# A change to a kernel

A Trainium2 kernel in Tile. Each change is traced through the code before it is run; then its result is given, and at the end why.

## The inputs

From the reference program:

~~~python
kernel_name = 'mk_conv_preact_d2_conv_nchw48_bc757a'
def setup_inputs(seed: int = 0):
    np.random.seed(seed)
    _w = jnp.asarray
    def _rec_inputs():
        import jax
        import jax.numpy as jnp
        _gk = jax.random.key(seed)
        x = -0.0004039 + 1 * jax.random.normal(jax.random.fold_in(_gk, 1), (32, 48, 64, 128), jnp.float32)
        return x
    x = _rec_inputs()
    def _L0_conv_setup():
        import jax, jax.numpy as jnp
        import numpy as np
        B, C, H, W = (32, 48, 64, 128)
        K = 5
        def _conv1d(x, w, b):
            y = jax.lax.conv_general_dilated(x, w, window_strides=(1,), padding=[(2, 2)], dimension_numbers=('NCH', 'OIH', 'NCH'))
            return y + b[None, :, None]
        key = jax.random.key(seed)
        ks = jax.random.split(key, 7)
        s = 0.02
        return {'x': jax.random.normal(ks[0], (B, C, H, W), dtype=jnp.float32), 'down_w': jax.random.normal(ks[1], (C, C, K), dtype=jnp.float32) * s, 'down_b': jax.random.normal(ks[2], (C,), dtype=jnp.float32) * s, 'right_w': jax.random.normal(ks[3], (C, C, K), dtype=jnp.float32) * s, 'right_b': jax.random.normal(ks[4], (C,), dtype=jnp.float32) * s, 'left_w': jax.random.normal(ks[5], (C, C, K), dtype=jnp.float32) * s, 'left_b': jax.random.normal(ks[6], (C,), dtype=jnp.float32) * s}
    _L0_conv_all = _L0_conv_setup()
    _L0_conv_in = {k: v for k, v in _L0_conv_all.items() if k in ('down_w', 'down_b', 'right_w', 'right_b', 'left_w', 'left_b', )}
    del _L0_conv_all
    def _L1_conv_setup():
        import jax, jax.numpy as jnp
        import numpy as np
        B, C, H, W = (32, 48, 64, 128)
        K = 5
        def _conv1d(x, w, b):
            y = jax.lax.conv_general_dilated(x, w, window_strides=(1,), padding=[(2, 2)], dimension_numbers=('NCH', 'OIH', 'NCH'))
            return y + b[None, :, None]
        key = jax.random.key(seed)
        ks = jax.random.split(key, 7)
        s = 0.02
        return {'x': jax.random.normal(ks[0], (B, C, H, W), dtype=jnp.float32), 'down_w': jax.random.normal(ks[1], (C, C, K), dtype=jnp.float32) * s, 'down_b': jax.random.normal(ks[2], (C,), dtype=jnp.float32) * s, 'right_w': jax.random.normal(ks[3], (C, C, K), dtype=jnp.float32) * s, 'right_b': jax.random.normal(ks[4], (C,), dtype=jnp.float32) * s, 'left_w': jax.random.normal(ks[5], (C, C, K), dtype=jnp.float32) * s, 'left_b': jax.random.normal(ks[6], (C,), dtype=jnp.float32) * s}
    _L1_conv_all = _L1_conv_setup()
    _L1_conv_in = {k: v for k, v in _L1_conv_all.items() if k in ('down_w', 'down_b', 'right_w', 'right_b', 'left_w', 'left_b', )}
    del _L1_conv_all
    return {
        "x": x,
        "L0_conv_down_w": _L0_conv_in["down_w"],
        "L0_conv_down_b": _L0_conv_in["down_b"],
        "L0_conv_right_w": _L0_conv_in["right_w"],
        "L0_conv_right_b": _L0_conv_in["right_b"],
        "L0_conv_left_w": _L0_conv_in["left_w"],
        "L0_conv_left_b": _L0_conv_in["left_b"],
        "L1_conv_down_w": _L1_conv_in["down_w"],
        "L1_conv_down_b": _L1_conv_in["down_b"],
        "L1_conv_right_w": _L1_conv_in["right_w"],
        "L1_conv_right_b": _L1_conv_in["right_b"],
        "L1_conv_left_w": _L1_conv_in["left_w"],
        "L1_conv_left_b": _L1_conv_in["left_b"],
    }
~~~

## The kernel

This version passes the check below.

~~~python
from contextlib import ExitStack
import concourse.bass as bass
import concourse.tile as tile
from concourse import mybir
from concourse._compat import with_exitstack
F32 = mybir.dt.float32
AF = mybir.ActivationFunctionType
ALU = mybir.AluOpType
C = 48
ODD = 64
P = ODD + C
TAPS = 5
GROUPS = 16
GN_EPS = 1e-5
G = 4
LANES = 2
NX = 2
DOWN, RIGHT, LEFT = range(3)
SIDES = (slice(0, C), slice(ODD, ODD + C))
@with_exitstack
def kernel_body(
    ctx: ExitStack,
    tc: tile.TileContext,
    x: bass.AP,
    w: bass.AP,
    bias: bass.AP,
    mask: bass.AP,
    out: bass.AP,
):
    nc = tc.nc
    B, _, H, W = x.shape
    HP, WP = H // 2, W // 2
    NCHAINS = B // G
    SEG = 512
    NSEG = HP * W // SEG
    cpool = ctx.enter_context(tc.tile_pool(name="cpool", bufs=1))
    carry_pool = ctx.enter_context(tc.tile_pool(name="carry", bufs=2))
    stat_pool = ctx.enter_context(tc.tile_pool(name="stat", bufs=2))
    dram = ctx.enter_context(tc.tile_pool(name="dram", bufs=1, space=bass.MemoryType.DRAM))
    ps_scan = ctx.enter_context(
        tc.tile_pool(name="ps_scan", bufs=3, space=bass.MemoryType.PSUM)
    )
    ps_stat = ctx.enter_context(
        tc.tile_pool(name="ps_stat", bufs=1, space=bass.MemoryType.PSUM)
    )
    w_sb = cpool.tile([P, 2, 3, 3, P], F32, tag="w_sb", name="w_sb")
    b_sb = cpool.tile([P, 2, 3], F32, tag="b_sb", name="b_sb")
    mask_sb = cpool.tile([P, P], F32, tag="mask_sb", name="mask_sb")
    xts = [
        [cpool.tile([P, HP, W], F32, tag=f"x{i}_{k}", name=f"x{i}_{k}") for k in range(NX)]
        for i in range(LANES)
    ]
    maps = [
        cpool.tile([P, G, WP, 2, HP], F32, tag=f"map{i}", name=f"map{i}")
        for i in range(LANES)
    ]
    lasts = [
        cpool.tile([P, G, WP], F32, tag=f"last{i}", name=f"last{i}") for i in range(LANES)
    ]
    mid = dram.tile([B, C, H, W], F32, tag="mid", name="mid")
    for i, t in enumerate(maps + [xt for lane in xts for xt in lane]):
        eng = nc.vector if i % 2 else nc.gpsimd
        eng.memset(t[32:64], 0.0)
    nc.scalar.dma_start(mask_sb, mask)
    nc.scalar.dma_start(b_sb, bias)
    nc.scalar.dma_start(w_sb, w)
    def rows(ap: bass.AP, b: int, side: int) -> bass.AP:
        return ap[b].rearrange("c (q r) w -> r c q w", r=2)[side]
    def load_x(lane: int, src: bass.AP, b: int) -> bass.AP:
        xt = xts[lane][b % G % NX]
        for side in range(2):
            nc.sync.dma_start(xt[SIDES[side]], rows(src, b, side))
        return xt
    def store_x(dst: bass.AP, b: int, xt: bass.AP):
        for side in range(2):
            nc.sync.dma_start(rows(dst, b, side), xt[SIDES[side]])
    def add_scan(lane: int, j: int, xt: bass.AP):
        nc.gpsimd.tensor_tensor(
            xt, xt, maps[lane][:, j].rearrange("c p r q -> c q (p r)"), ALU.add
        )
    def stats(xt: bass.AP, key: str):
        def small(n, name):
            return stat_pool.tile([P, n], F32, tag=name, name=f"{name}_{key}")
        st = stat_pool.tile([P, NSEG, 6], F32, tag="st", name=f"st_{key}")
        flat = xt.rearrange("c q w -> c (q w)")
        for s in range(NSEG):
            nc.vector.bn_stats(st[:, s, :], flat[:, bass.ts(s, SEG)])
        mv = small(2, "mv")
        nc.vector.bn_aggr(mv, st.rearrange("c s k -> c (s k)"))
        ps = ps_stat.tile([P, 2], F32, tag="ps_stat", name=f"ps_stat_{key}")
        nc.tensor.matmul(ps[:, 0:1], mask_sb, mv[:, 0:1], start=True, stop=True)
        mean = small(1, "mean")
        nc.vector.tensor_copy(mean, ps[:, 0:1])
        dev = small(1, "dev")
        nc.vector.tensor_sub(dev, mv[:, 0:1], mean)
        sq = small(1, "sq")
        nc.vector.scalar_tensor_tensor(sq, dev, dev, mv[:, 1:2], ALU.mult, ALU.add)
        nc.tensor.matmul(ps[:, 1:2], mask_sb, sq, start=True, stop=True)
        var = small(1, "var")
        nc.vector.tensor_scalar(var, ps[:, 1:2], GN_EPS, None, ALU.add)
        std = small(1, "std")
        nc.scalar.activation(std, var, AF.Sqrt)
        r0 = small(1, "r0")
        nc.vector.reciprocal(r0, std)
        t0 = small(1, "t0")
        nc.vector.scalar_tensor_tensor(t0, var, r0, r0, ALU.mult, ALU.mult)
        t1 = small(1, "t1")
        nc.vector.tensor_scalar(t1, t0, -0.5, 1.5, ALU.mult, ALU.add)
        scale = small(1, "scale")
        nc.vector.tensor_mul(scale, r0, t1)
        offset = small(1, "offset")
        nc.vector.scalar_tensor_tensor(offset, mean, -1.0, scale, ALU.mult, ALU.mult)
        return scale, offset
    def normalize(lane: int, j: int, xt: bass.AP, scale: bass.AP, offset: bass.AP):
        view = xt.rearrange("c q (p r) -> c p r q", r=2)
        for hs in range(2):
            hsl = SIDES[hs]
            nc.scalar.activation(
                maps[lane][SIDES[0], j, :, hs, :],
                view[hsl, :, 0, :],
                AF.Identity,
                bias=offset[hsl],
                scale=scale[hsl],
            )
            nc.gpsimd.tensor_scalar(
                maps[lane][SIDES[1], j, :, hs, :],
                view[hsl, :, 1, :],
                scale[hsl],
                offset[hsl],
                ALU.mult,
                ALU.add,
            )
    def step(lane: int, layer: int, way: int, key: str, prev, inp, dst):
        n = prev.shape[2]
        ps = ps_scan.tile([P, G, n], F32, tag=f"ps{lane}", name=f"ps_{key}")
        wt = w_sb[:, layer, way]
        nc.tensor.matmul(ps, wt[:, 1], prev, start=True, stop=False)
        nc.tensor.matmul(
            ps[:, :, 1:n], wt[:, 0], prev[:, :, 0 : n - 1], start=False, stop=False
        )
        nc.tensor.matmul(
            ps[:, :, 0 : n - 1], wt[:, 2], prev[:, :, 1:n], start=False, stop=True
        )
        nc.vector.scalar_tensor_tensor(
            dst, ps, b_sb[:, layer, way : way + 1], inp, ALU.add, ALU.add
        )
    def place(lane: int, h: int, carry: bass.AP):
        q, hs = divmod(h, 2)
        for ws in range(2):
            nc.scalar.copy(maps[lane][SIDES[hs], :, :, ws, q], carry[SIDES[ws]])
    def scan(lane: int, layer: int, key: str, early):
        m, last = maps[lane], lasts[lane]
        def row(h):
            return m[:, :, :, h % 2, h // 2]
        def col(v):
            return m[:, :, v // 2, v % 2, :]
        for h in range(1, H):
            dst = row(h) if h < H - 1 else last
            step(lane, layer, DOWN, f"{key}d{h}", row(h - 1), row(h), dst)
            yield
        place(lane, H - 1, last)
        prev = last
        for h in range(H - 2, -1, -1):
            carry = carry_pool.tile(
                [P, G, WP], F32, tag=f"carry{lane}", name=f"carry_{key}u{h}"
            )
            inp = row(h - 1) if h else last
            step(lane, layer, DOWN, f"{key}u{h}", prev, inp, carry)
            place(lane, h, carry)
            prev = carry
            yield
        for v in range(1, W):
            step(lane, layer, RIGHT, f"{key}r{v}", col(v - 1), col(v), col(v))
            yield
        for v in range(W - 2, -1, -1):
            if v == 24:
                early()
            step(lane, layer, LEFT, f"{key}l{v}", col(v + 1), col(v), col(v))
            yield
    def run_lane(lane: int):
        chains = list(range(lane, NCHAINS, LANES))
        for j in range(G):
            b = chains[0] * G + j
            xt = load_x(lane, x, b)
            normalize(lane, j, xt, *stats(xt, f"x{b}"))
            yield
        for ci, chain in enumerate(chains):
            b0 = chain * G
            for layer, (src, dst) in enumerate(((x, mid), (mid, out))):
                tiles = []
                def fetch():
                    tiles.append(load_x(lane, src, b0 + len(tiles)))
                def early():
                    for _ in range(NX):
                        fetch()
                yield from scan(lane, layer, f"{chain}L{layer}", early)
                for j in range(G):
                    xt, b = tiles[j], b0 + j
                    add_scan(lane, j, xt)
                    store_x(dst, b, xt)
                    yield
                    if layer == 0:
                        normalize(lane, j, xt, *stats(xt, f"m{b}"))
                    elif ci + 1 < len(chains):
                        nb = chains[ci + 1] * G + j
                        xt = load_x(lane, x, nb)
                        normalize(lane, j, xt, *stats(xt, f"x{nb}"))
                    if len(tiles) < G:
                        fetch()
                    yield
    lanes = [run_lane(i) for i in range(LANES)]
    while lanes:
        lanes = [lane for lane in lanes if next(lane, "end") != "end"]
_WAYS = ("down", "right", "left")
def _weights(np, inputs):
    w = np.zeros((P, 2, 3, 3, P), np.float32)
    b = np.zeros((P, 2, 3), np.float32)
    for layer in range(2):
        for way, name in enumerate(_WAYS):
            taps = np.asarray(inputs[f"L{layer}_conv_{name}_w"]).transpose(2, 1, 0)
            bias = np.asarray(inputs[f"L{layer}_conv_{name}_b"])
            for so in range(2):
                b[SIDES[so], layer, way] = bias
                for si in range(2):
                    for d in range(3):
                        k = 2 * (d - 1) + si - so + TAPS // 2
                        if 0 <= k < TAPS:
                            w[SIDES[si], layer, way, d, SIDES[so]] = taps[k]
    return w, b
def _group_mask(np):
    group = np.full(P, -1)
    for s in SIDES:
        group[s] = np.arange(C) // (C // GROUPS)
    same = (group[:, None] == group[None, :]) & (group[:, None] >= 0)
    return np.where(same, np.float32(GROUPS / (2 * C)), np.float32(0))
def kernel(**inputs):
    import numpy as np
    import concourse.bacc as bacc
    from concourse.bass_utils import run_bass_kernel_spmd
    x = np.ascontiguousarray(inputs["x"])
    w, b = _weights(np, inputs)
    arrays = {"in_x": x, "in_w": w, "in_b": b, "in_mask": _group_mask(np)}
    nc = bacc.Bacc("TRN2", target_bir_lowering=False, num_devices=1)
    args = [
        nc.dram_tensor(name, a.shape, mybir.dt.from_np(a.dtype), kind="ExternalInput").ap()
        for name, a in arrays.items()
    ]
    args.append(nc.dram_tensor("out_0", x.shape, F32, kind="ExternalOutput").ap())
    with tile.TileContext(nc) as tc:
        kernel_body(tc, *args)
    r = run_bass_kernel_spmd(nc, [arrays], core_ids=[0])
    return r.results[0]["out_0"]
~~~

## The check

Each version is built for the chip and then run in the instruction-level simulator with its race detector on. The run must end, and the outputs must be finite and agree with the reference within bounds. A version can fail by a data race, a semaphore race, a deadlock, NaN or inf, wrong values, a read of memory that it has not written, or a refusal by the build. The simulator fills memory that was never written with NaN and refuses most reads of bytes that still belong to an earlier tile. Tile gives a tile its slot at its first write; tiles of one tag take their slots in the order in which the code first writes them, while other ready work may be reordered; a deadlock over slots is found when the kernel is built.

## Change 1, to the kernel above

~~~diff
--- before.py
+++ after.py
@@ -12,11 +12,39 @@
 TAPS = 5
 GROUPS = 16
 GN_EPS = 1e-5
-G = 4
-LANES = 2
-NX = 2
+SIDES = (slice(0, C), slice(ODD, ODD + C))
+GB = 8
+HB = GB // 2
+E8 = 8
+FULL = 128
+NG = E8 * C // FULL
+SHIFT = 20
+CH = 2
+RB = 8
 DOWN, RIGHT, LEFT = range(3)
-SIDES = (slice(0, C), slice(ODD, ODD + C))
+LOADS = tuple(slice(a, b) for a, b in ((0, 4), (4, 12), (12, 20))) + tuple(
+    slice(a, min(a + 8, 64)) for a in range(20, 64, 8)
+)
+EARLY = 3
+PRODUCTS = (
+    (0, 0, 0),
+    (0, 1, 0),
+    (1, 0, 0),
+    (1, 1, 0),
+    (2, 0, -1),
+    (2, 1, 0),
+    (1, 2, 0),
+    (0, 2, 1),
+    (2, 2, 0),
+)
+def pieces():
+    for e in range(E8):
+        lo = C * e
+        while lo < C * (e + 1):
+            hi = min(C * (e + 1), (lo // FULL + 1) * FULL)
+            yield e, lo - C * e, hi - C * e, lo // FULL, lo % FULL
+            lo = hi
+PIECES = tuple(pieces())
 @with_exitstack
 def kernel_body(
     ctx: ExitStack,
@@ -29,188 +57,306 @@
 ):
     nc = tc.nc
     B, _, H, W = x.shape
-    HP, WP = H // 2, W // 2
-    NCHAINS = B // G
-    SEG = 512
-    NSEG = HP * W // SEG
+    HP = H // 2
+    NK = W // E8
+    N = NK * GB
+    ROW = NG * N
+    PAIR = W * GB
+    NGRP = B // GB
+    NCH = HP // CH
     cpool = ctx.enter_context(tc.tile_pool(name="cpool", bufs=1))
-    carry_pool = ctx.enter_context(tc.tile_pool(name="carry", bufs=2))
     stat_pool = ctx.enter_context(tc.tile_pool(name="stat", bufs=2))
     dram = ctx.enter_context(tc.tile_pool(name="dram", bufs=1, space=bass.MemoryType.DRAM))
-    ps_scan = ctx.enter_context(
-        tc.tile_pool(name="ps_scan", bufs=3, space=bass.MemoryType.PSUM)
+    ps_row = ctx.enter_context(
+        tc.tile_pool(name="ps_row", bufs=1, space=bass.MemoryType.PSUM)
+    )
+    ps_col = ctx.enter_context(
+        tc.tile_pool(name="ps_col", bufs=2, space=bass.MemoryType.PSUM)
     )
     ps_stat = ctx.enter_context(
         tc.tile_pool(name="ps_stat", bufs=1, space=bass.MemoryType.PSUM)
     )
-    w_sb = cpool.tile([P, 2, 3, 3, P], F32, tag="w_sb", name="w_sb")
-    b_sb = cpool.tile([P, 2, 3], F32, tag="b_sb", name="b_sb")
-    mask_sb = cpool.tile([P, P], F32, tag="mask_sb", name="mask_sb")
-    xts = [
-        [cpool.tile([P, HP, W], F32, tag=f"x{i}_{k}", name=f"x{i}_{k}") for k in range(NX)]
-        for i in range(LANES)
+    def const(shape, name):
+        return cpool.tile(shape, F32, tag=name, name=name)
+    arena = const([FULL, SHIFT * ROW + HP * PAIR], "arena")
+    wd = const([FULL, len(PRODUCTS), FULL], "wd")
+    wc = const([P, 2, 3, P], "wc")
+    bd = const([FULL, 2, NG], "bd")
+    bc = const([P, 2, 3], "bc")
+    mask_sb = const([P, P], "mask_sb")
+    maskp = const([P, NG, FULL], "maskp")
+    last = const([FULL, ROW], "last")
+    nats = [const([P, CH, PAIR], f"nat{i}") for i in range(2)]
+    perms = [const([P, CH, PAIR], f"perm{i}") for i in range(2)]
+    stages = [
+        [dram.tile([H, C, PAIR], F32, tag=f"{k}{g}", name=f"{k}{g}") for g in range(NGRP)]
+        for k in ("xin", "mid")
     ]
-    maps = [
-        cpool.tile([P, G, WP, 2, HP], F32, tag=f"map{i}", name=f"map{i}")
-        for i in range(LANES)
-    ]
-    lasts = [
-        cpool.tile([P, G, WP], F32, tag=f"last{i}", name=f"last{i}") for i in range(LANES)
-    ]
-    mid = dram.tile([B, C, H, W], F32, tag="mid", name="mid")
-    for i, t in enumerate(maps + [xt for lane in xts for xt in lane]):
-        eng = nc.vector if i % 2 else nc.gpsimd
-        eng.memset(t[32:64], 0.0)
+    rows = arena[:, 0 : H * ROW].rearrange("p (h o n) -> p h o n", h=H, o=NG)
+    cols = arena[0:P, SHIFT * ROW :].rearrange(
+        "p (q e k b) -> p q e k b", q=HP, e=E8, k=NK
+    )
+    nc.gpsimd.memset(arena[32:64], 0.0)
+    for t in nats + perms:
+        nc.vector.memset(t[32:64], 0.0)
+    nc.vector.memset(wd, 0.0)
     nc.scalar.dma_start(mask_sb, mask)
-    nc.scalar.dma_start(b_sb, bias)
-    nc.scalar.dma_start(w_sb, w)
-    def rows(ap: bass.AP, b: int, side: int) -> bass.AP:
-        return ap[b].rearrange("c (q r) w -> r c q w", r=2)[side]
-    def load_x(lane: int, src: bass.AP, b: int) -> bass.AP:
-        xt = xts[lane][b % G % NX]
-        for side in range(2):
-            nc.sync.dma_start(xt[SIDES[side]], rows(src, b, side))
-        return xt
-    def store_x(dst: bass.AP, b: int, xt: bass.AP):
-        for side in range(2):
-            nc.sync.dma_start(rows(dst, b, side), xt[SIDES[side]])
-    def add_scan(lane: int, j: int, xt: bass.AP):
-        nc.gpsimd.tensor_tensor(
-            xt, xt, maps[lane][:, j].rearrange("c p r q -> c q (p r)"), ALU.add
-        )
-    def stats(xt: bass.AP, key: str):
-        def small(n, name):
-            return stat_pool.tile([P, n], F32, tag=name, name=f"{name}_{key}")
-        st = stat_pool.tile([P, NSEG, 6], F32, tag="st", name=f"st_{key}")
-        flat = xt.rearrange("c q w -> c (q w)")
-        for s in range(NSEG):
-            nc.vector.bn_stats(st[:, s, :], flat[:, bass.ts(s, SEG)])
-        mv = small(2, "mv")
-        nc.vector.bn_aggr(mv, st.rearrange("c s k -> c (s k)"))
-        ps = ps_stat.tile([P, 2], F32, tag="ps_stat", name=f"ps_stat_{key}")
-        nc.tensor.matmul(ps[:, 0:1], mask_sb, mv[:, 0:1], start=True, stop=True)
-        mean = small(1, "mean")
-        nc.vector.tensor_copy(mean, ps[:, 0:1])
-        dev = small(1, "dev")
-        nc.vector.tensor_sub(dev, mv[:, 0:1], mean)
-        sq = small(1, "sq")
-        nc.vector.scalar_tensor_tensor(sq, dev, dev, mv[:, 1:2], ALU.mult, ALU.add)
-        nc.tensor.matmul(ps[:, 1:2], mask_sb, sq, start=True, stop=True)
-        var = small(1, "var")
-        nc.vector.tensor_scalar(var, ps[:, 1:2], GN_EPS, None, ALU.add)
-        std = small(1, "std")
+    nc.scalar.dma_start(bc, bias)
+    for e, c0, c1, o, p0 in PIECES:
+        nc.scalar.dma_start(bd[p0 : p0 + c1 - c0, :, o], bias[c0:c1, :, DOWN])
+        nc.scalar.dma_start(maskp[:, o, p0 : p0 + c1 - c0], mask[:, c0:c1])
+    def load_row_weights(layer: int, eng):
+        for eo, a0, a1, o, m0 in PIECES:
+            for k in range(TAPS):
+                shift, ei = divmod(eo + k - TAPS // 2, E8)
+                d, si = divmod(k, 2)
+                for e, c0, c1, i, p0 in PIECES:
+                    if e == ei:
+                        eng.dma_start(
+                            wd[
+                                p0 : p0 + c1 - c0,
+                                PRODUCTS.index((i, o, shift)),
+                                m0 : m0 + a1 - a0,
+                            ],
+                            w[SIDES[si], layer, DOWN, d, SIDES[0]][c0:c1, a0:a1],
+                        )
+    def load_col_weights(layer: int, eng):
+        eng.dma_start(wc, w[:, layer, RIGHT : LEFT + 1])
+    def stat_tile(n, name, key):
+        return stat_pool.tile([P, n], F32, tag=name, name=f"{name}_{key}")
+    def collect(st, j: int, t, key: str):
+        for b in range(GB):
+            nc.vector.bn_stats(st[:, b, j, :], t[:, b])
+    def scaling(st, key: str):
+        mv = stat_tile(2 * GB, "mv", key).rearrange("p (b k) -> p b k", k=2)
+        for b in range(GB):
+            nc.vector.bn_aggr(mv[:, b], st[:, b].rearrange("p j k -> p (j k)"))
+        ps = ps_stat.tile([FULL, NG + 1, 2 * GB], F32, tag="ps_stat", name=f"ps_{key}")
+        nc.tensor.matmul(ps[0:P, NG, 0:GB], mask_sb, mv[:, :, 0], start=True, stop=True)
+        pair = stat_tile(2 * GB, "pair", key)
+        nc.vector.tensor_copy(pair[:, 0:GB], mv[:, :, 0])
+        dev = stat_tile(GB, "dev", key)
+        nc.vector.tensor_tensor(dev, mv[:, :, 0], ps[0:P, NG, 0:GB], ALU.subtract)
+        sq = stat_tile(GB, "sq", key)
+        nc.vector.tensor_tensor(sq, dev, dev, ALU.mult)
+        nc.vector.tensor_tensor(pair[:, GB:], sq, mv[:, :, 1], ALU.add)
+        for o in range(NG):
+            nc.tensor.matmul(ps[:, o], maskp[:, o], pair, start=True, stop=True)
+        def small(name, bufs=None):
+            t = stat_pool.tile(
+                [FULL, NG * GB], F32, tag=name, name=f"{name}_{key}", bufs=bufs
+            )
+            return t.rearrange("p (o b) -> p o b", o=NG)
+        var = small("var")
+        nc.vector.tensor_scalar(var, ps[:, 0:NG, GB:], GN_EPS, None, ALU.add)
+        mean = small("mean")
+        nc.vector.tensor_copy(mean, ps[:, 0:NG, 0:GB])
+        std = small("std")
         nc.scalar.activation(std, var, AF.Sqrt)
-        r0 = small(1, "r0")
+        r0 = small("r0")
         nc.vector.reciprocal(r0, std)
-        t0 = small(1, "t0")
-        nc.vector.scalar_tensor_tensor(t0, var, r0, r0, ALU.mult, ALU.mult)
-        t1 = small(1, "t1")
-        nc.vector.tensor_scalar(t1, t0, -0.5, 1.5, ALU.mult, ALU.add)
-        scale = small(1, "scale")
-        nc.vector.tensor_mul(scale, r0, t1)
-        offset = small(1, "offset")
+        t0 = small("t0")
+        nc.vector.tensor_tensor(t0, var, r0, ALU.mult)
+        t1 = small("t1")
+        nc.vector.tensor_tensor(t1, t0, r0, ALU.mult)
+        t2 = small("t2")
+        nc.vector.tensor_scalar(t2, t1, -0.5, 1.5, ALU.mult, ALU.add)
+        scale = small("scale", 2 * NGRP)
+        nc.vector.tensor_tensor(scale, r0, t2, ALU.mult)
+        offset = small("offset", 2 * NGRP)
         nc.vector.scalar_tensor_tensor(offset, mean, -1.0, scale, ALU.mult, ALU.mult)
         return scale, offset
-    def normalize(lane: int, j: int, xt: bass.AP, scale: bass.AP, offset: bass.AP):
-        view = xt.rearrange("c q (p r) -> c p r q", r=2)
-        for hs in range(2):
-            hsl = SIDES[hs]
-            nc.scalar.activation(
-                maps[lane][SIDES[0], j, :, hs, :],
-                view[hsl, :, 0, :],
-                AF.Identity,
-                bias=offset[hsl],
-                scale=scale[hsl],
+    def prepare(g: int):
+        st = stat_pool.tile([P, GB, NCH, 6], F32, tag="st", name=f"st_x{g}", bufs=1)
+        for j in range(NCH):
+            nat, perm = nats[j % 2], perms[j % 2]
+            h0 = 2 * CH * j
+            nat = nat.rearrange("p r n -> p (r n)").rearrange("p (b n) -> p b n", b=GB)
+            for s in range(2):
+                h = h0 + s * CH
+                nc.sync.dma_start(
+                    nat[SIDES[s]],
+                    x[g * GB : (g + 1) * GB, :, h : h + CH].rearrange(
+                        "b c h w -> c b (h w)"
+                    ),
+                )
+            collect(st, j, nat, f"x{g}_{j}")
+            nat = nat.rearrange("p b (r k e) -> p r e k b", r=CH, e=E8)
+            perm5 = perm.rearrange("p r (e k b) -> p r e k b", e=E8, k=NK)
+            for r in range(CH):
+                nc.gpsimd.tensor_copy(perm5[:, r], nat[:, r])
+            for s in range(2):
+                h = h0 + s * CH
+                nc.sync.dma_start(
+                    stages[0][g][h : h + CH].rearrange("h c n -> c h n"), perm[SIDES[s]]
+                )
+            yield
+        return scaling(st, f"x{g}")
+    def fetch(layer: int, g: int, j: int, scale, offset):
+        hs = LOADS[j]
+        src = stages[layer][g][hs].rearrange("h c (e n) -> e c h n", e=E8)
+        for e, c0, c1, o, p0 in PIECES:
+            nc.sync.dma_start(rows[p0 : p0 + c1 - c0, hs, o], src[e][c0:c1])
+        view = rows[:, hs].rearrange("p h o (k b) -> p o b h k", b=GB)
+        for o in range(NG):
+            for b in range(GB):
+                nc.scalar.activation(
+                    view[:, o, b],
+                    view[:, o, b],
+                    AF.Identity,
+                    bias=offset[:, o, b : b + 1],
+                    scale=scale[:, o, b : b + 1],
+                )
+    def hand_over(j: int):
+        qs = slice(RB // 2 * j, RB // 2 * (j + 1))
+        for r in range(2):
+            src = rows[:, RB * j : RB * (j + 1)].rearrange("p (q r) o n -> r o p q n", r=2)
+            dst = cols[SIDES[r], qs].rearrange("p q e k b -> e p q (k b)")
+            for e, c0, c1, o, p0 in PIECES:
+                nc.sync.dma_start(dst[e][c0:c1], src[r, o][p0 : p0 + c1 - c0])
+    def residual(layer: int, g: int, q: int, i: int, st):
+        nat, perm = nats[i % 2], perms[i % 2]
+        src = stages[layer][g].rearrange("(q r) c n -> r c q n", r=2)
+        for r in range(2):
+            nc.sync.dma_start(nat[SIDES[r]], src[r, :, q : q + CH])
+        res = cols[:, q : q + CH].rearrange("p q e k b -> p q (e k b)")
+        if layer == 0:
+            nc.gpsimd.tensor_tensor(res, res, nat, ALU.add)
+            dst = stages[1][g].rearrange("(q r) c n -> r c q n", r=2)
+            for r in range(2):
+                nc.sync.dma_start(dst[r, :, q : q + CH], res[SIDES[r]])
+            collect(
+                st,
+                i,
+                cols[:, q : q + CH].rearrange("p q e k b -> p b (q e k)"),
+                f"m{g}_{i}",
             )
-            nc.gpsimd.tensor_scalar(
-                maps[lane][SIDES[1], j, :, hs, :],
-                view[hsl, :, 1, :],
-                scale[hsl],
-                offset[hsl],
-                ALU.mult,
-                ALU.add,
+        else:
+            for t in range(CH):
+                nc.gpsimd.tensor_tensor(
+                    perm[:, t].rearrange("p (b k e) -> p b k e", b=GB, k=NK),
+                    cols[:, q + t].rearrange("p e k b -> p b k e"),
+                    nat[:, t].rearrange("p (e k b) -> p b k e", e=E8, k=NK),
+                    ALU.add,
+                )
+                for r in range(2):
+                    nc.sync.dma_start(
+                        out[g * GB : (g + 1) * GB, :, 2 * (q + t) + r].rearrange(
+                            "b c w -> c b w"
+                        ),
+                        perm[SIDES[r], t].rearrange("p (b w) -> p b w", b=GB),
+                    )
+    def row_step(layer: int, key: str, prev, inp, dst):
+        ps = [
+            ps_row.tile([FULL, N], F32, tag=f"row{o}", name=f"row{o}_{key}")
+            for o in range(NG)
+        ]
+        left = [sum(1 for p in PRODUCTS if p[1] == o) for o in range(NG)]
+        seen = [0] * NG
+        for n, (i, o, s) in enumerate(PRODUCTS):
+            seen[o] += 1
+            a, b = max(0, -s) * GB, N - max(0, s) * GB
+            nc.tensor.matmul(
+                ps[o][:, a:b],
+                wd[:, n],
+                prev[:, i, a + s * GB : b + s * GB],
+                start=seen[o] == 1,
+                stop=seen[o] == left[o],
             )
-    def step(lane: int, layer: int, way: int, key: str, prev, inp, dst):
-        n = prev.shape[2]
-        ps = ps_scan.tile([P, G, n], F32, tag=f"ps{lane}", name=f"ps_{key}")
-        wt = w_sb[:, layer, way]
+            if seen[o] == left[o]:
+                nc.vector.scalar_tensor_tensor(
+                    dst[:, o], ps[o], bd[:, layer, o : o + 1], inp[:, o], ALU.add, ALU.add
+                )
+    def col_step(layer: int, way: int, half: int, key: str, v0: int, v1: int):
+        def col(v):
+            k, e = divmod(v, E8)
+            return cols[:, :, e, k, half * HB : (half + 1) * HB]
+        prev, dst = col(v0), col(v1)
+        ps = ps_col.tile([P, HP, HB], F32, tag=f"col{half}", name=f"col_{key}")
+        wt = wc[:, way - RIGHT]
         nc.tensor.matmul(ps, wt[:, 1], prev, start=True, stop=False)
         nc.tensor.matmul(
-            ps[:, :, 1:n], wt[:, 0], prev[:, :, 0 : n - 1], start=False, stop=False
+            ps[:, 1:HP], wt[:, 0], prev[:, 0 : HP - 1], start=False, stop=False
         )
         nc.tensor.matmul(
-            ps[:, :, 0 : n - 1], wt[:, 2], prev[:, :, 1:n], start=False, stop=True
+            ps[:, 0 : HP - 1], wt[:, 2], prev[:, 1:HP], start=False, stop=True
         )
         nc.vector.scalar_tensor_tensor(
-            dst, ps, b_sb[:, layer, way : way + 1], inp, ALU.add, ALU.add
+            dst, ps, bc[:, layer, way : way + 1], dst, ALU.add, ALU.add
         )
-    def place(lane: int, h: int, carry: bass.AP):
-        q, hs = divmod(h, 2)
-        for ws in range(2):
-            nc.scalar.copy(maps[lane][SIDES[hs], :, :, ws, q], carry[SIDES[ws]])
-    def scan(lane: int, layer: int, key: str, early):
-        m, last = maps[lane], lasts[lane]
-        def row(h):
-            return m[:, :, :, h % 2, h // 2]
-        def col(v):
-            return m[:, :, v // 2, v % 2, :]
+    passes = [(layer, g) for layer in range(2) for g in range(NGRP)]
+    coeffs = {}
+    mid_stats = {}
+    def drive(gen, key):
+        coeffs[key] = yield from gen
+    def drain(n: int):
+        layer, g = passes[n]
+        st = None
+        if layer == 0:
+            st = stat_pool.tile([P, GB, NCH, 6], F32, tag="st", name=f"st_m{g}", bufs=1)
+        first = (H - SHIFT) * ROW // (CH * PAIR) + 1
+        order = list(range(first)) + list(range(NCH - 1, first - 1, -1))
+        loads = list(range(EARLY, len(LOADS))) if n + 1 < len(passes) else []
+        for i, j in enumerate(order):
+            residual(layer, g, CH * j, i, st)
+            free = SHIFT + (i + 1) * CH * PAIR // ROW
+            while loads and (i >= first or LOADS[loads[0]].stop <= free):
+                fetch(*passes[n + 1], loads.pop(0), *coeffs[passes[n + 1]])
+            yield
+        if layer == 0:
+            coeffs[1, g] = scaling(st, f"m{g}")
+    def scans(n: int):
+        layer, g = passes[n]
+        key = f"{layer}{g}"
         for h in range(1, H):
-            dst = row(h) if h < H - 1 else last
-            step(lane, layer, DOWN, f"{key}d{h}", row(h - 1), row(h), dst)
-            yield
-        place(lane, H - 1, last)
-        prev = last
+            row_step(layer, f"{key}d{h}", rows[:, h - 1], rows[:, h], rows[:, h])
+            yield "down", h
+        nc.gpsimd.tensor_copy(last, rows[:, H - 1].rearrange("p o n -> p (o n)"))
+        end = last.rearrange("p (o n) -> p o n", o=NG)
         for h in range(H - 2, -1, -1):
-            carry = carry_pool.tile(
-                [P, G, WP], F32, tag=f"carry{lane}", name=f"carry_{key}u{h}"
+            row_step(
+                layer, f"{key}u{h}", rows[:, h + 1], rows[:, h - 1] if h else end, rows[:, h]
             )
-            inp = row(h - 1) if h else last
-            step(lane, layer, DOWN, f"{key}u{h}", prev, inp, carry)
-            place(lane, h, carry)
-            prev = carry
-            yield
+            if h % RB == 0:
+                hand_over(h // RB)
+            yield "up", h
         for v in range(1, W):
-            step(lane, layer, RIGHT, f"{key}r{v}", col(v - 1), col(v), col(v))
-            yield
+            for half in range(2):
+                col_step(layer, RIGHT, half, f"{key}r{v}{half}", v - 1, v)
+            yield "right", v
         for v in range(W - 2, -1, -1):
-            if v == 24:
-                early()
-            step(lane, layer, LEFT, f"{key}l{v}", col(v + 1), col(v), col(v))
-            yield
-    def run_lane(lane: int):
-        chains = list(range(lane, NCHAINS, LANES))
-        for j in range(G):
-            b = chains[0] * G + j
-            xt = load_x(lane, x, b)
-            normalize(lane, j, xt, *stats(xt, f"x{b}"))
-            yield
-        for ci, chain in enumerate(chains):
-            b0 = chain * G
-            for layer, (src, dst) in enumerate(((x, mid), (mid, out))):
-                tiles = []
-                def fetch():
-                    tiles.append(load_x(lane, src, b0 + len(tiles)))
-                def early():
-                    for _ in range(NX):
-                        fetch()
-                yield from scan(lane, layer, f"{chain}L{layer}", early)
-                for j in range(G):
-                    xt, b = tiles[j], b0 + j
-                    add_scan(lane, j, xt)
-                    store_x(dst, b, xt)
-                    yield
-                    if layer == 0:
-                        normalize(lane, j, xt, *stats(xt, f"m{b}"))
-                    elif ci + 1 < len(chains):
-                        nb = chains[ci + 1] * G + j
-                        xt = load_x(lane, x, nb)
-                        normalize(lane, j, xt, *stats(xt, f"x{nb}"))
-                    if len(tiles) < G:
-                        fetch()
-                    yield
-    lanes = [run_lane(i) for i in range(LANES)]
-    while lanes:
-        lanes = [lane for lane in lanes if next(lane, "end") != "end"]
+            for half in range(2):
+                col_step(layer, LEFT, half, f"{key}l{v}{half}", v + 1, v)
+            yield "left", v
+    load_row_weights(0, nc.scalar)
+    load_col_weights(0, nc.scalar)
+    for _ in drive(prepare(0), (0, 0)):
+        pass
+    for j in range(len(LOADS)):
+        fetch(0, 0, j, *coeffs[0, 0])
+    for n, (layer, g) in enumerate(passes):
+        nxt = passes[n + 1] if n + 1 < len(passes) else None
+        left_over = drain(n - 1) if n else None
+        ahead = None
+        if nxt and nxt[0] == 0:
+            ahead = drive(prepare(nxt[1]), nxt)
+        for stage, i in scans(n):
+            if stage in ("down", "up") and left_over:
+                t = i if stage == "down" else 2 * H - 2 - i
+                due = t % 2 == 0 if t <= 18 else t % 6 == 0
+                if due and next(left_over, "end") == "end":
+                    left_over = None
+            if stage == "right":
+                if ahead and i % 7 == 0 and next(ahead, "end") == "end":
+                    ahead = None
+                if i == 1 and nxt and nxt[0] != layer:
+                    load_row_weights(nxt[0], nc.sync)
+            if stage == "left" and nxt and i % 32 == 31 and i < 96:
+                fetch(*nxt, 2 - i // 32, *coeffs[nxt])
+        if nxt and nxt[0] != layer:
+            load_col_weights(nxt[0], nc.sync)
+    for _ in drain(len(passes) - 1):
+        pass
 _WAYS = ("down", "right", "left")
 def _weights(np, inputs):
     w = np.zeros((P, 2, 3, 3, P), np.float32)
~~~

### Trace

1. The diff, in order.
 - Constants: `GB=8`, `E8=8`, `NG=3`, `SHIFT=20`, `CH=2`, `RB=8`, and the `LOADS`, `PRODUCTS`, `PIECES` tables.
 - Pools: `ps_row` bufs=1, `ps_col` bufs=2, `ps_stat` bufs=1. `carry` is gone.
 - Tiles: `arena` (views `rows`, `cols`), `wd`, `wc`, `bd`, `bc`, `maskp`, `last`, `nats`, `perms`, and DRAM `stages`.
 - Setup: memsets, weight and mask loads.
 - Functions: `scaling`, `prepare`, `fetch`, `hand_over`, `residual`, `row_step`, `col_step`, `drain`, `scans`, and the driver loop.

2. SBUF bytes per partition. `arena` is (7680+32768)*4 = 161792. `wd` is 4608, `wc` 2688, `bd` and `bc` 32 each after padding, `mask_sb` 448, `maskp` 1536, `last` 1536, `nats` 16384, `perms` 16384. The sum is 205440.
 The stat pool holds mv 128, pair 128, dev 64, sq 64, st 3072, seven `small` tags 1344, and scale and offset 1536. That is 6336, for a total of 211776.
 The usable space is about 212,800, so about 1,000 bytes remain. The passing version adds up to about 212320, so this one is smaller.

3. PSUM. Three `row` tags take 3 banks, two `col` tags with two buffers take 4, and `ps_stat` takes 1, which makes 8 of 8. Each accumulation group sits alone in its bank. In `ps_stat` every matmul is start and stop at once, so a start that clears the bank's bits loses nothing; the Trainium skill's PSUM page says that only bits are cleared, not data.

4. Does `PRODUCTS` cover every needed pair? Chunks are e0, e1 in o=0; e2 split over o=0 and 1; e3, e4 in 1; e5 split over 1 and 2; e6, e7 in 2. Taps reach two chunks either way. With shift 0 this gives (0,0), (0,1), (1,0), (1,1), (1,2), (2,1), (2,2). eo=0,1 reach back to e6, e7 with shift -1, giving (2,0,-1). eo=6,7 reach e0, e1 with shift 1, giving (0,2,1). All nine are listed, so `PRODUCTS.index` always finds its entry.
 The first products for o=0,1,2 are (0,0,0), (0,1,0), (1,2,0), all with shift 0 and full width. For s=-1, `ps[8:128]` takes `prev[0:120]`; for s=1, `ps[0:120]` takes `prev[8:128]`.
 `d, si = divmod(k, 2)` inverts `k = 2*(d-1)+si-so+2` at so=0.

5. Up scan in place. h=62 reads rows 63 and 61 and writes 62; h=61 reads rows 62 and 60. At h=0 the input is `end`, copied from row 63 before the up scan. Row 63 keeps its down result, as `place(lane, H - 1, last)` did.

6. Does `hand_over` overwrite live rows? It writes elements 7680+4096j to 7680+4096(j+1).
 - j=7: 36352 to 40448, above the rows (end 24576).
 - j=4: 24064 to 28160, rows 62 and 63, already copied by j=7.
 - j=3: 19968 to 24064, rows 52 to 62, copied by j=6 and 7.
 - j=1: 11776 to 15872, rows 30 to 41, copied by j=3, 4 and 5.
 - j=0: 7680 to 11776, rows 20 to 30, copied by j=2 and 3.
 The next `prev`, row 8j, lies below each destination from j=3 down, and for j=4 row 32 is at 12288. Both views belong to one tile, so the accesses are tracked.

7. Next pass's loads. The left stage fetches at i=95, 63, 31, giving indices 0, 1, 2: rows 0 to 19, which end at 7680 where `cols` begins.
 In `drain`, `first = 16896//2048+1 = 9`. `free` for i=0..8 is 25, 30, 36, 41, 46, 52, 57, 62, 68. Loads ending at 28, 36, 44, 52, 60, 64 go out at i=1, 2, 4, 5, 7, 8. Drained columns reach 11776 at i=1 (row 28 ends at 10752) and 13824 at i=2 (row 36 ends at 13824 exactly). At i=8 they reach 26112 against 24576. No undrained column is overwritten.

8. Are the rows fetched before their step is written? Drain entries i=0..8 run after steps h=2, 4, ..., 18. Row 20 is fetched after step 4 and row 63 after step 18, so each precedes its `row_step`.
 Entries 9 to 15 run at t=24 to 60, handling j=15 down to 9. `scaling` comes at t=66. The first `hand_over` is at h=56, t=70, after every drain. Closed.

9. Coefficients. `prepare` yields 16 times and needs 17 calls; multiples of 7 up to 127 give 18. `coeffs[nxt]` exists before i=95 of the left stage. For (1,0) it comes from `drain(0)` during pass 1.
 `scale` and `offset` have 8 buffers for 8 calls. `st` has one, but mid statistics end at t=66 and preparation begins in the right stage, so the uses are serial and no slot cycle forms.

10. Unwritten bytes. `cols` uses partitions 0:112, while `hand_over` writes 0:48 and 64:112. Partitions 48:64 are zero from `memset(arena[32:64])`, or hold finite row data where the views overlap. `wc` rows 48:64 are zero and so are mask rows, so nothing finite there leaks. `nats` 48:64 stay zero, and `perms` gets full-height copies. `rows` receives all 128 partitions, since `PIECES` covers 384 values; `bd` and `maskp` columns likewise.

11. Layouts. `x` gives w = k*8+e through `(r k e)`. The stage keeps (e k b), and `fetch` and `hand_over` preserve (k b). The output writes `(b k e)` back. `residual` adds raw `xin` or `mid`, as `add_scan` did, and mid statistics follow the addition. bn_stats takes 256 elements, equal counts throughout, and the mask weight 1/6 matches 3 channels times 2 sides.

12. Weight switch. `load_row_weights(1)` is written after the last row step of pass 3, and `load_col_weights` after its last column step. The zero blocks of `wd` are the same in both layers.

13. Operand rules. GpSimd touches no PSUM, and compute partition starts are 0 or 32. Each VectorE instruction has at most one PSUM tensor. Patterns keep partition plus three dims. The `bd` load has a last dim of stride 3, which DMA lowers per element; whether the builder objects is not shown.

14. Weighing. The riskiest new access is the fetch of rows over drained columns in the arena; `LOADS[loads[0]].stop <= free` closes it, with an exact fit at i=2. The tight SBUF total fits. What remains is the builder's view of strided DMAs and its overlap tracking between the two views. The forecast is a pass.

Verdict before the run: it passes the check (chance of passing: 84 in 100).

### Result

The version passed the check. It also gave the right result on a Trainium2 chip.

## Why change 1 passed

A near version deadlocked:

~~~text
DeadlockException: Deadlock detected!
Tile scale_x3_15072 (needed by I-15073, InstTensorTensor from kernel.py::163) is waiting for a slot of tag 'scale' of pool 'stat' (bufs=2); all of that tag's slots are held by scale_m0_7259, scale_m1_12668.
If the tiles on a line above must be live at the same time, raise bufs= for their tag or give some of them another tag.
  line 394, in kernel: with tile.TileContext(nc) as tc:
~~~

From that version to this one (the hunks that bear on the fault; 3 others are left out):

~~~diff
--- before.py
+++ after.py
@@ -143,6 +143,8 @@
         for o in range(NG):
             nc.tensor.matmul(ps[:, o], maskp[:, o], pair, start=True, stop=True)
-        def small(name):
-            t = stat_tile(NG * GB, name, key, FULL)
+        def small(name, bufs=None):
+            t = stat_pool.tile(
+                [FULL, NG * GB], F32, tag=name, name=f"{name}_{key}", bufs=bufs
+            )
             return t.rearrange("p (o b) -> p o b", o=NG)
         var = small("var")
@@ -160,7 +162,7 @@
         t2 = small("t2")
         nc.vector.tensor_scalar(t2, t1, -0.5, 1.5, ALU.mult, ALU.add)
-        scale = small("scale")
+        scale = small("scale", 2 * NGRP)
         nc.vector.tensor_tensor(scale, r0, t2, ALU.mult)
-        offset = small("offset")
+        offset = small("offset", 2 * NGRP)
         nc.vector.scalar_tensor_tensor(offset, mean, -1.0, scale, ALU.mult, ALU.mult)
         return scale, offset
~~~

The easiest place to break is how long `scale` and `offset` live. `scaling` runs eight times. The layer-0 results stored by `coeffs[1, g] = scaling(st, f"m{g}")` stay unread until `fetch` loads pass (1, g), two passes later. For m0, x2, m1, x3 and m2 have also been computed by then.

The near version allocated both with `small("scale")` and `small("offset")`, so the pool's `bufs=2` applied. Its message names `scale_x3_15072` as waiting while `scale_m0_7259` and `scale_m1_12668` hold both slots. The waiting instruction is a TensorTensor, which matches `nc.vector.tensor_tensor(scale, r0, t2, ALU.mult)`. Pass (0, 3) needs x3. m0 is read only in loads for (1, 0), written after (0, 3)'s row steps, and m1 is read later still. Neither slot can be freed in time.

Here `small("scale", 2 * NGRP)` and `small("offset", 2 * NGRP)`, with `bufs=bufs` passed to `stat_pool.tile`, give 8 slots for 8 tiles, so no slot of these tags is ever reused. The rule comes from the message (tiles live together need that many slots of their tag), and the counts come from the code. The cost is 1536 bytes for the two tags, inside a total of 211776 against about 212,800.

The trace in hindsight. The forecast was right. Step 9 decided it: "8 buffers for 8 calls" recounts as NGRP = 4, with four x and four mid results. It did not trace how long m0 and m1 stay live, yet the count suffices. Recomputed: the 211776-byte total, the eight PSUM banks, the nine products, the `hand_over` ranges, `first` = 9, the `free` values and the 17 calls of `prepare` against 18 chances. Step 14 ranked the arena overlap as riskiest, and the passing run confirms its arithmetic. The doubts on the strided `bd` load and on tracking between the two arena views are settled by the passing run: the build accepted the load and the race detector reported nothing. The chip run gave the right result.

To carry over. When a software-pipelined rewrite stores small per-group results for a later pass, count how many tiles of each tag are live between first write and last read, and compare that with the tag's own `bufs` instead of the pool default.
